# A change to a kernel

A Trainium2 kernel in raw Bass. Each change is traced through the code before it is run; then its result is given, and at the end why.

## The inputs

From the reference program:

~~~python
kernel_name = 'mk_decoder_preln_d1_seqx_r8_9d40ed'
~~~

The reference program's inputs, by name, type and shape:

~~~text
x: float32 [4, 512, 128]
ctx_1024: float32 [4, 77, 128]
L0_attn_w_norm_in: float32 [128]
L0_attn_conv_w: float32 [128, 4]
L0_attn_conv_b: float32 [128]
L0_attn_wq: float32 [128, 512]
L0_attn_wk: float32 [128, 512]
L0_attn_wv: float32 [128, 1024]
L0_attn_w_out: float32 [1024, 128]
L0_attn_w_spike: float32 [128, 512]
L0_attn_w_au: float32 [128, 64]
L0_attn_b_au: float32 [64]
L0_attn_w_ad: float32 [64, 512]
L0_attn_b_ad: float32 [512]
L0_attn_alpha_spike: float32 [1, 8, 64]
L0_attn_w_beta: float32 [128, 8]
L0_attn_b_beta: float32 [8]
L0_attn_beta_spike: float32 [1, 8, 64]
L0_attn_w_hn: float32 [8, 128]
L0_attn_w_u1: float32 [128, 64]
L0_attn_b_u1: float32 [64]
L0_attn_w_u2: float32 [64, 128]
L0_attn_b_u2: float32 [128]
L0_attn_w_ffn: float32 [128]
L0_attn_w_ff1: float32 [128, 512]
L0_attn_w_ff3: float32 [128, 512]
L0_attn_w_ff2: float32 [512, 128]
L0_xattn_Wq: float32 [128, 1024]
L0_xattn_bq: float32 [1024]
L0_xattn_Wk: float32 [128, 1024]
L0_xattn_bk: float32 [1024]
L0_xattn_Wv: float32 [128, 1024]
L0_xattn_bv: float32 [1024]
L0_xattn_Wo: float32 [1024, 128]
L0_xattn_bo: float32 [128]
L0_xattn_ln_gamma: float32 [128]
L0_xattn_ln_beta: float32 [128]
L0_ffn_k0: bool [256, 512]
L0_ffn_k1: bool [512, 512]
L0_ffn_k2: bool [512, 128]
L0_ffn_s0: float32 []
L0_ffn_s1: float32 []
L0_ffn_s2: float32 []
~~~

## The kernel

This version passes the check below. Parts that the changes do not touch are left out, as marked.

~~~python
from contextlib import ExitStack
import concourse.bass as bass
from concourse import mybir
P = 128
F32 = mybir.dt.float32
U32 = mybir.dt.uint32
U8 = mybir.dt.uint8
ACT = mybir.ActivationFunctionType
ALU = mybir.AluOpType
AX = mybir.AxisListType
VEC = {}
_at = 0
# ... lines 13 to 18 left out
NVEC = _at
def decoder_kernel(nc, x, ctx_in, vec_in, wq, wk, w_spike, wv, w_out, w_au, w_ad, w_beta, w_u1, w_u2,
                   w_ff1, w_ff3, w_ff2, Wq, Wk, Wv, Wo, k0, k1, k2, out):
    B, T, D = x.shape
    TOK = B * T
    NT = TOK // P
    DK, DV = 64, 128
    HP = wq.shape[1] // P
    C = 64
    NC = T // C
    LEVELS = 6
# ... lines 30 to 33 left out
    S = ctx_in.shape[1]
# ... lines 35 to 37 left out
    with ctx:
        def sb(name, shape, dt=F32):
            return ctx.enter_context(nc.sbuf_tensor(name, shape, dt))
        def sem(name):
            return ctx.enter_context(nc.semaphore(name))
        banks = ctx.enter_context(nc.psum_tensor("banks", [P, 8 * 512], F32))
        bank = [banks[:, 512 * i:512 * i + 512] for i in range(8)]
# ... lines 45 to 47 left out
        aT, bT = gates[:, 0], gates[:, 1]
        zT = sb("zT", [P, TOK])
        hT = sb("hT", [P, TOK])
        wv_sb = sb("wv_sb", [P, HP, 2, DV])
# ... lines 52 to 54 left out
        bdones = sb("bdones", [P, P])
# ... lines 56 to 76 left out
        wad_sb = region([HP, P])
        wbeta_rep = region([HP, 2, DK])
        bspike_bd = region([HP, P])
        auT_all = region([TOK])
# ... lines 81 to 83 left out
        NQK = 2 * HP
        GROUPS = 4
        ROWS = P // GROUPS
        NPAIR = T // P
# ... lines 88 to 108 left out
        half = sb("half", [P, NT])
# ... lines 110 to 147 left out
        bc_mm, qk_ok = sem("bc_mm"), sem("qk_ok")
        charged, fired = sem("charged"), sem("fired")
        NQ_ALL = NQK * NPAIR
# ... lines 151 to 158 left out
        def charge(ve, t):
# ... lines 160 to 162 left out
            ve.scalar_tensor_tensor(mem[:, :, t], neg_mem, -0.9, mem[:, :, t], ALU.mult, ALU.add).then_inc(charged, 1)
# ... lines 164 to 178 left out
        W = C // 2
        beta_ring = spare_region([2, HP, TOK // NC])
        EA = spare_region([3, LEVELS + 1, HP, C])
        spk = spare_region([2, B * C])
        zal = spare_region([B * C])
        used[0] = h0_at
        al0 = region([B * C])
        be0 = region([B * C])
        Z = region([LEVELS - 1, HP, C])
        X = region([HP, C])
        assert used[0] <= au_at
        used[0] = au_at
        KS = region([2, HP, C])
# ... lines 192 to 195 left out
        XT = region([2, HP, C])
        assert used[0] <= wqk_at
        used[0] = wqk_at
        KSn = region([2, HP, C])
        res = region([HP, DV])
        assert used[0] <= sq_at
        used[0] = sq_at
        KQ = region([4, 2, HP, C])
# ... lines 204 to 206 left out
        U = region([HP, DV])
        On = region([HP, DV])
        used[0] = prologue_end
        late_mask = region([LEVELS, W])
        eye = region([C])
        ms = mom[:, 0:4, 0:HP]
        def paired(k):
# ... lines 214 to 220 stand in the diff
        zeroed, cleared = sem("zeroed"), sem("cleared")
        folded = sem("folded")
        kq_ok = sem("kq_ok")
# ... lines 224 to 229 left out
        e_ok = sem("e_ok")
        x_init = sem("x_init")
        x0_mm, x0_ok = sem("x0_mm"), sem("x0_ok")
        z_mm, z_ok = sem("z_mm"), sem("z_ok")
        x_mm, x_ok = sem("x_mm"), sem("x_ok")
        xt_mm, xt_ok = sem("xt_mm"), sem("xt_ok")
        ksn_mm, ksn_ok = sem("ksn_mm"), sem("ksn_ok")
        res_mm, res_ok = sem("res_mm"), sem("res_ok")
        u_mm, u_ok = sem("u_mm"), sem("u_ok")
# ... lines 239 to 244 stand in the diff
        s_dec, s_mm, s_ok = sem("s_dec"), sem("s_mm"), sem("s_ok")
        yout_mm, yout_ok = sem("yout_mm"), sem("yout_ok")
        ROUNDS = NC * B
        NKQ = LEVELS + 1
        NKS = LEVELS
        NTOT = LEVELS - 1
        NINV = LEVELS - 1
        NX = NINV - 1
        NZERO = 6
        NFOLD = LEVELS + 1
        head_rows = [slice(C * par, C * par + C) for par in range(2)]
        def first_half(t, l):
            return t.rearrange("p a (j s t) -> p a j s t", s=2, t=1 << l)[:, :, :, 0, :]
# ... lines 258 to 272 stand in the diff
                self.it, self.b = it, it % B
                self.tok = slice(self.b * T + c * C, self.b * T + c * C + C)
                self.c = c
                self.two, self.three, self.four = it % 2, it % 3, it % 4
                self.chunk = slice(self.b * C, self.b * C + C)
        class Gate:
            def __init__(self, n):
                self.n, self.c, self.hp, self.two = n, n // HP, n % HP, n % 2
            def tokens(self, t):
                return t.rearrange("p (b t) -> p b t", b=B)[:, :, self.c * C:self.c * C + C]
        def by_chunk(t):
            return t.rearrange("p (b t) -> p b t", b=B)
        GATES = NC * HP
        QUARTER = C // HP
# ... lines 287 to 296 left out
        with nc.Block() as block:
            @block.sync
            def _(sp):
# ... lines 300 to 316 left out
            def _(gp):
# ... lines 318 to 321 left out
                gp.memset(half[:, :], -0.5).then_inc(consts, 1)
                gp.memset(h0T[:, :, 0:PAD], 0.0).then_inc(consts, 1)
                gp.memset(mean_w[:, :], 1.0 / D).then_inc(consts, 1)
                gp.memset(bdones[:, :], 1.0).then_inc(consts, 1)
# ... lines 326 to 339 left out
                def scales(first, n, done):
                    cols = slice(first * B, (first + n) * B)
                    gp.wait_ge(mean_ok, first + n)
                    gp.wait_ge(ss_ok, first + n)
# ... lines 344 to 346 left out
                    gp.tensor_tensor(inv_std[:, cols], spread_eps[:, cols], half[:, cols], ALU.pow).then_inc(st, 1)
                    gp.wait_ge(st, done + 2)
                    gp.tensor_tensor(total[:, cols], square_sum[:, cols], inv_std[:, cols], ALU.mult).then_inc(st, 1)
                    gp.wait_ge(st, done + 3)
                    gp.tensor_tensor(total[:, cols], total[:, cols], inv_std[:, cols], ALU.mult).then_inc(st, 1)
# ... lines 352 to 355 left out
                    gp.tensor_tensor(r2[:, cols], spread_eps[:, cols], half[:, cols], ALU.pow).then_inc(st, 1)
                    gp.wait_ge(st, done + 6)
                    gp.tensor_tensor(rr[:, cols], inv_std[:, cols], r2[:, cols], ALU.mult).then_inc(st, 1)
                    gp.wait_ge(st, done + 7)
                    gp.tensor_tensor(bh[:, cols], neg_mean[:, cols], rr[:, cols], ALU.mult).then_inc(std_ok, 1)
                    gp.tensor_tensor(bz[:, cols], neg_mean[:, cols], inv_std[:, cols], ALU.mult).then_inc(std_ok, 1)
# ... lines 362 to 365 left out
                gp.wait_ge(masks, 2 + 3 * LEVELS)
                gp.memset(wad_sb[R:P], 0.0).then_inc(padded, 1)
                gp.wait_ge(padded, 1)
                gp.memset(auT_all[R:P], 0.0).then_inc(padded, 1)
# ... lines 370 to 373 left out
                for par in range(2):
                    gp.tensor_copy(pick[:, ROWS + par:ROWS + par + 1], bdones[:, C * par:C * par + 1]).then_inc(pick_ok, 1)
# ... lines 376 to 378 left out
                gp.memset(EA, 0.0).then_inc(cleared, 1)
                gp.wait_ge(cleared, 1)
                gp.wait_ge(folded, NFOLD)
                for slot in range(3):
                    gp.tensor_copy(EA[:, slot, 0], eye.unsqueeze(1).broadcast_to([P, HP, C])).then_inc(zeroed, 1)
                gp.wait_ge(h_ok, NPAIR)
                gp.memset(Z, 0.0).then_inc(zeroed, 1)
# ... lines 386 to 389 left out
                def keys(n):
                    if n.it >= 2:
                        gp.wait_ge(ksn_mm, n.it - 1)
                    gp.wait_ge(beta_ok, (n.c + 1) * HP)
                    gp.wait_ge(qk_ok, NQK * (n.c // 2 + 1))
                    gp.tensor_tensor(KS[:, n.two], kT[:, :, n.tok], beta_ring[:, n.c % 2, :, n.chunk], ALU.mult)\
                        .then_inc(keys_ok, 1)
                def products(n):
# ... lines 398 to 401 left out
                    gp.wait_ge(alpha_ok, (n.c + 1) * HP)
                    a = aT[:, :, n.tok].rearrange("p a (j s) -> p a j s", s=2)
                    gp.tensor_tensor(tot_of[1], a[:, :, :, 0], a[:, :, :, 1], ALU.mult).then_inc(tot_ok, 1)
# ... lines 405 to 412 left out
                    gp.tensor_tensor(decay[:, n.b, :], tot_of[NTOT][:, :, 0], tot_of[NTOT][:, :, 1],
                                     ALU.mult).then_inc(dec_ok, 1)
                def root(n):
                    gp.wait_ge(o_sq, n.it + 1)
                    gp.tensor_tensor(ms[:, 0, :], ms[:, 0, :], ms[:, 3, :], ALU.add).then_inc(ms_ok, 1)
# ... lines 418 to 427 left out
            def _(ve):
                def row_sums(k):
                    ve.wait_ge(x_loaded[k], 16)
                    ve.tensor_reduce(of_pair(total, k), x_in(k), AX.X, ALU.add).then_inc(sum_done, 1)
                    ve.wait_ge(sum_done, k + 1)
                    ve.tensor_scalar(of_pair(neg_mean, k), of_pair(total, k), -1.0 / D, None, ALU.mult).then_inc(mean_ok, 1)
# ... lines 434 to 437 left out
                def keep_au(k):
                    ve.wait_ge(au_sg, k + 1)
                    ve.scalar_tensor_tensor(in_pair(auT, k), by_batch(bank[AU_BANK][0:R, :]), v("b_au", 0, R),
                                            by_batch(au_sig[:, k % 2]), ALU.add, ALU.mult).then_inc(au_ok, 1)
# ... lines 442 to 446 left out
                def invert(n):
# ... lines 448 to 450 left out
                    ve.tensor_scalar(nrm_e, nrm, 1e-6, None, ALU.add).then_inc(nrm_add, 1)
                    ve.wait_ge(nrm_add, n + 1)
                    ve.reciprocal(nrm_e, nrm_e).then_inc(nrm_inv, 1)
                def scale(k, j):
                    ve.wait_ge(bc_mm, 2 * k + j // GROUPS + 1)
                    ve.wait_ge(raw_ok, k * NQK + j + 1)
                    ve.tensor_tensor(qk_dst(j, k), qk_dst(j, k), by_batch(bank[spread_bank(k, j % GROUPS)]), ALU.mult)\
                        .then_inc(qk_ok, 1)
# ... lines 459 to 461 left out
                def scale_key(n):
                    ve.wait_ge(alpha_ok, (n.c + 1) * HP)
# ... lines 464 to 467 left out
                def scale_query(n):
                    ve.tensor_tensor(KQ[:, n.four, 1], qT[:, :, n.tok], aT[:, :, n.tok], ALU.mult).then_inc(kq_ok, 1)
                def prefix(n, l):
                    ve.wait_ge(lvl_mm, n.it * LEVELS + l + 1)
# ... lines 472 to 481 left out
                    ve.tensor_tensor(second, second, by, ALU.mult).then_inc(kq_ok, 1)
                def suffix(n, l):
                    first = first_half(KS[:, n.two], l)
                    ve.wait_ge(lvl_mm, n.it * LEVELS + l + 1)
# ... lines 486 to 492 left out
                    ve.tensor_tensor(first, first, by, ALU.mult).then_inc(ks_ok, 1)
                def diagonal(n):
# ... lines 495 to 497 left out
                    ve.tensor_tensor(EA[:, n.three, LEVELS], diag_out, eye.unsqueeze(1).broadcast_to([P, HP, C]), ALU.mult)\
                        .then_inc(aq_ok, 1)
                    ve.wait_ge(aq_ok, n.it + 1)
                def keep(n, l):
                    late = late_mask[:, l].rearrange("p (j t) -> p j t", t=1 << l).bitcast(U32).unsqueeze(1).unsqueeze(1)\
                        .broadcast_to([P, 2, HP, W >> l, 1 << l])
                    pair = EA[:, n.three].rearrange("p e a t -> p e (a t)")[:, l:LEVELS + 1:LEVELS - l]
                    kept = pair.rearrange("p x (a j s t) -> p x a j s t", a=HP, s=2, t=1 << l)[:, :, :, :, 1]
                    if l:
                        ve.wait_ge(e_ok, n.it * LEVELS + l)
                    ve.copy_predicated(kept, late, level_out(l).rearrange("p a x j t -> p x a j t")).then_inc(e_ok, 1)
# ... lines 509 to 515 stand in the diff
                    ve.tensor_tensor(at_, at_, packed(psXT, l), ALU.add).then_inc(xt_ok, 1)
                def update(n, half):
                    ve.wait_ge(s_dec, n.it + 1)
                    ve.wait_ge(s_mm, n.it + 1)
                    heads = slice(2 * half, 2 * half + 2)
                    ve.tensor_tensor(state[:, n.b, heads, :], state[:, n.b, heads, :], value_out[:, heads], ALU.add)\
                        .then_inc(s_ok, 1)
                def spikes(g):
                    ve.wait_ge(fired, (g.c + 1) * C + 1)
                    if g.n >= 2:
                        ve.wait_ge(beta_mm, g.n - 1)
                    ve.tensor_scalar(by_chunk(spk[:, g.two]), g.tokens(aT[:, g.hp]), 1.0, None, ALU.is_gt)\
                        .then_inc(spk_ok, 1)
                def drive(g):
                    ve.wait_ge(ab_mm, g.n + 1)
                    ve.wait_ge(spk_ok, g.n + 1)
                    if g.n:
                        ve.wait_ge(al0_ok, g.n)
                    ve.scalar_tensor_tensor(zal, spk[:, g.two], v("alpha_spike", g.hp), psG[:, 0:B * C],
# ... lines 535 to 548 stand in the diff
                        ve.tensor_scalar(wout_sb[:, h, :], wout_sb[:, h, :], v("w_hn", h), None, ALU.mult)\
                            .then_inc(wout_ok, 1)
                def spike(t, h):
# ... lines 552 to 555 left out
                def body(prev, cur, nxt, aft, aft2, gate, gate_old, scan, ramp):
                    for l in range(1, NINV + 1):
# ... lines 558 to 562 left out
                        spike(scan, h)
                        if nxt and l < NINV:
                            add_x(nxt, l)
# ... lines 566 to 571 stand in the diff
                        spike(scan, h + 3)
                        if aft:
                            suffix(aft, l)
                        spike(scan, h + 4)
                        if aft:
                            keep(aft, l)
                        spike(scan, h + 5)
                        if l == 1 and gate:
                            spikes(gate)
                        if l == 2 and gate_old:
# ... lines 582 to 597 stand in the diff
                    spike(scan, 6 * NINV + 1)
# ... lines 599 to 604 stand in the diff
                    row_sums(k)
                ve.memset(neg_mem, 0.0).then_inc(fired, 1)
                ve.wait_ge(vec_in_ok, 16)
# ... lines 608 to 611 left out
                for hp in range(HP):
                    ve.tensor_scalar(bspike_bd[:, hp, :], bdones[:, :], v("beta_spike", hp), None, ALU.mult)\
                        .then_inc(gate_w, 1)
                ve.wait_ge(masks, 2 + 3 * LEVELS)
                for l in range(LEVELS):
                    halves = mask[:, l, :].rearrange("p (x j s t) -> p x j s t", x=2, s=2, t=1 << l)[:, :, :, 1, :]
                    ve.tensor_tensor(late_mask[:, l].rearrange("p (j t) -> p j t", t=1 << l), halves[:, 0], halves[:, 1],
                                     ALU.add).then_inc(folded, 1)
                ve.wait_ge(eye_ok, 1)
                ve.tensor_tensor(eye, ident[:, 0:C], ident[:, C:2 * C], ALU.add).then_inc(folded, 1)
                ve.wait_ge(folded, NFOLD)
                first = [Gate(g) for g in range(HP)]
# ... lines 624 to 675 left out
            def _(pe):
# ... lines 677 to 683 left out
                def turn_z(k):
                    pe.wait_ge(zn_ok, k + 1)
                    pe.wait_ge(qk_ok, NQK)
# ... lines 687 to 702 left out
                def drive_in(n):
                    pe.wait_ge(h_ok, n // HP + 1)
                    if n >= HP:
                        pe.wait_ge(qk_ok, NQK)
# ... lines 707 to 727 left out
                def sum_squares(k, h):
# ... lines 729 to 735 left out
                    for g, rows in enumerate(group_rows):
                        last = pe.matmul(bank[SS_BANK][rows, :], pick[:, at:at + ROWS], sq_buf[:, GROUPS * h + g, :],
                                         start=k <= 1 and h == 0, stop=k in (0, NPAIR - 1) and h == 1, skip_group_check=True)
                    last.then_inc(ss_mm, 1)
                def spread_norm(k, h):
# ... lines 741 to 748 left out
                    pe.wait_ge(sq_ok, NQ_ALL if k else NQK)
                    if k or h:
                        pe.wait_ge(qk_ok, k * NQK + GROUPS * h)
                    at = DK * norm_row(k, h)
                    for g, rows in enumerate(group_rows):
# ... lines 754 to 760 stand in the diff
                        pe.wait_ge(folded, NFOLD)
                        pe.wait_ge(sd_ok, NSD)
                        pe.wait_ge(qk_ok, NQK)
                    pe.wait_ge(kq_ok, n.it * NKQ + l + 1)
                    if l == 0:
                        pe.wait_ge(keys_ok, n.it + 1)
                    else:
                        pe.wait_ge(ks_ok, n.it * NKS + l)
                    if n.it or l:
# ... lines 770 to 792 stand in the diff
                    if n.it >= 2:
                        pe.wait_ge(s_ok, (n.it - 1) * 2)
                        pe.wait_ge(s_mm, n.it - 1)
                    for head in crossed:
                        (rows, hp), (to, a) = from_head(*head), to_time(*head)
                        last = pe.matmul(ksn_out[to, a], KS[rows, n.two, hp], eye[rows], start=True, stop=True)
                    last.then_inc(ksn_mm, 1)
                def make_z(n, l):
                    pe.wait_ge(e_ok, n.it * LEVELS + l + 1)
                    if n.it == 0 and l == 1:
                        pe.wait_ge(qk_ok, NQ_ALL)
                    if l == 1:
# ... lines 805 to 832 stand in the diff
                    pe.wait_ge(ksn_ok, min(n.it + 2, ROUNDS))
# ... lines 834 to 855 stand in the diff
                    if swap:
                        pe.wait_ge(o_half, n.it + 1)
                    elif n.it:
                        pe.wait_ge(yout_ok, n.it * 2)
                    for s in range(2):
                        for par in range(2):
                            hp = 2 * ((par + swap) % 2) + s
                            (rows, hp), (to, a) = from_head(par, hp), to_time(par, hp)
# ... lines 864 to 869 stand in the diff
                        pe.wait_ge(au_ok, NPAIR)
# ... lines 871 to 878 stand in the diff
                    if g.n == 0:
                        pe.wait_ge(gate_w, 1 + HP)
                    pe.matmul(psG[:, 0:B * C], wbeta_rep[:, g.hp].rearrange("p a b -> p (a b)"), g.tokens(hT[:, :]),
                              start=True, stop=False, skip_group_check=True)
                    pe.matmul(psG[:, 0:B * C], bspike_bd[:, g.hp, :], spk[:, g.two],
                              start=False, stop=True, skip_group_check=True).then_inc(beta_mm, 1)
                def read_chunk(n):
# ... lines 886 to 902 stand in the diff
                    pe.wait_ge(on_ok, n.it + 1)
                    for a in range(HP):
                        last = pe.transpose(turned[:, a, :], On[:, a, :], ident[:, :])
                    last.then_inc(yout_mm, 1)
                def body(prev, cur, nxt, aft, aft2, gate, gate_old, scan, ramp):
                    for l in range(1, NINV + 1):
# ... lines 909 to 914 left out
                        if nxt:
                            make_z(nxt, l)
                        if l == 1 and gate_old:
                            beta_sums(gate_old)
                        if l == 2 and nxt:
                            turn_ks(nxt)
                        if cur:
# ... lines 922 to 925 left out
                            if l == 5:
                                read_state(cur, 0)
                                write_state(cur)
# ... lines 929 to 944 stand in the diff
                        read_chunk(cur)
                    if aft2:
                        level(aft2, 0)
                first = [Gate(g) for g in range(HP)]
                pe.wait_ge(eye_ok, 1)
                for _ in range(7):
# ... lines 951 to 968 left out
                project(6, 2)
                sum_squares(0, 0)
# ... lines 971 to 987 stand in the diff
                beta_sums(first[2])
# ... lines 989 to 994 stand in the diff
                project(21, 4)
                sum_squares(2, 1)
# ... lines 997 to 1006 left out
            def _(ac):
# ... lines 1008 to 1043 left out
                def keep_z(k):
                    ac.wait_ge(zn_mm, k + 1)
                    ac.copy(in_pair(zT[:, :], k), by_batch(bank[6 + k % 2])).then_inc(zT_ok, 1)
# ... lines 1047 to 1051 left out
                def keep_drive(n):
                    ac.wait_ge(sd_mm, n + 1)
                    ac.mul(in_pair(aT[:, n % HP], n // HP), by_batch(bank[drive_bank(n)]), 2.0).then_inc(sd_ok, 1)
# ... lines 1055 to 1059 left out
                def keep_qk(n, count=1):
                    for m in range(n, n + count):
# ... lines 1062 to 1065 left out
                        ac.copy(qk_dst(j, k), by_batch(bank[project_bank(m)])).then_inc(raw_ok, 1)
# ... lines 1067 to 1069 left out
                def norm_root(n):
                    ac.wait_ge(ss_mm, (2, 2 * NPAIR)[n])
                    if n:
                        ac.wait_ge(nrm_add, n)
# ... lines 1074 to 1080 stand in the diff
                        ac.wait_ge(cleared, 2)
# ... lines 1082 to 1088 stand in the diff
                def keep_ks(n):
                    ac.wait_ge(ksn_mm, n.it + 1)
                    ac.copy(KSn[:, n.two], ksn_out).then_inc(ksn_ok, 1)
# ... lines 1092 to 1098 left out
                def keep_res(n):
                    ac.wait_ge(res_mm, n.it + 1)
                    ac.copy(res, value_out).then_inc(res_ok, 1)
                def keep_u(n):
                    ac.wait_ge(u_mm, n.it + 1)
                    ac.copy(U, value_out).then_inc(u_ok, 1)
# ... lines 1105 to 1119 left out
                def soft_alpha(g):
                    ac.wait_ge(zal_ok, g.n + 1)
                    if g.n:
                        ac.wait_ge(alpha_ok, g.n)
                    ac.activation(al0, zal, ACT.Sigmoid, bias=v("b_ad", g.hp)).then_inc(al0_ok, 1)
                def soft_beta(g):
                    ac.wait_ge(beta_mm, g.n + 1)
                    if g.n:
                        ac.wait_ge(beta_ok, g.n)
                    ac.activation(be0, psG[:, 0:B * C], ACT.Sigmoid, bias=v("b_beta", g.hp)).then_inc(be0_ok, 1)
# ... lines 1130 to 1168 left out
                first = [Gate(g) for g in range(HP)]
# ... lines 1170 to 1255 left out
        sq, cen, gate, y1, n0, x1, n1 = [region([T]) for _ in range(7)]
# ... lines 1257 to 1296 left out
        with nc.Block() as block:
            @block.sync
            def _(sp):
# ... lines 1300 to 1323 left out
            def _(gp):
                gp.memset(KB, 0.0).then_inc(kb_zero, 1)
                gp.wait_ge(tw, TW_SIGN)
                gp.tensor_scalar(w0_sb, k0_sb, 2.0, -1.0, ALU.mult, ALU.add).then_inc(signs, 1)
                gp.tensor_scalar(w1_sb, k1_sb, 2.0, -1.0, ALU.mult, ALU.add).then_inc(signs, 1)
                gp.tensor_scalar(w2_sb, k2_sb, 2.0, -1.0, ALU.mult, ALU.add).then_inc(signs, 1)
                gp.wait_ge(signs, 3)
                gp.tensor_tensor(w0_sb[:, 0], w0_sb[:, 0], w0_sb[:, 1], ALU.subtract).then_inc(signs, 1)
                gp.tensor_scalar(s0x2, v("s0"), 2.0, None, ALU.mult).then_inc(signs, 1)
                gp.tensor_scalar(s1x2, v("s1"), 2.0, None, ALU.mult).then_inc(signs, 1)
                gp.tensor_tensor(centre_w, ident[:, :], mean_w[:, :], ALU.subtract).then_inc(signs, 1)
                def root(b, k):
                    gp.wait_ge(n_eps, b * NORMS + k + 1)
                    gp.tensor_tensor(stat[:, 1], stat[:, 0], half[:, 0:NTB], ALU.pow).then_inc(n_rs, 1)
# ... lines 1338 to 1350 left out
            def _(pe):
# ... lines 1352 to 1408 left out
                def feed_forward(b):
# ... lines 1410 to 1420 left out
                    for f in range(FT):
                        pe.wait_ge(ff_ok, b * FT + f + 1)
                        pe.matmul(bank[0][:, :], wff2_sb[:, f, :], FH[:, f, :], start=f == 0, stop=False,
                                  skip_group_check=True)
# ... lines 1425 to 1470 left out
                def weigh(b, n):
# ... lines 1472 to 1478 left out
                    for h in range(XH):
                        a, par = h // 2, h % 2
# ... lines 1481 to 1607 left out
            def _(ac):
# ... lines 1609 to 1612 left out
                def keep_centred(b, k):
# ... lines 1614 to 1620 left out
                    ac.copy(cen, bank[2][:, :]).then_inc(cen_out, 1)
# ... lines 1622 to 1624 left out
                def front_gate(b):
# ... lines 1626 to 1628 left out
                    ac.activation(gate, bank[5][:, :], ACT.Sigmoid, bias=v("b_u2")).then_inc(gate_ok, 1)
# ... lines 1630 to 1653 left out
                def keep_values(b):
                    ac.wait_ge(vb_mm, b + 1)
                    for j in range(2):
                        ac.copy(VB[:, j * 512:(j + 1) * 512], (bank[2], bank[7])[j][0:S, :]).then_inc(vb_ok, 1)
# ... lines 1658 to 1675 left out
                def keep_row(b):
# ... lines 1677 to 1679 left out
                    ac.copy(y_t, bank[3][:, :]).then_inc(row_out, 1)
                ac.wait_ge(kb_zero, 1)
                for b in range(B + 1):
# ... lines 1683 to 1685 left out
                    if b == 0:
                        ac.wait_ge(ctx_mm, 1)
                        ac.copy(ctxT, bank[0][:, 0:B * S].rearrange("p (b s) -> p b s", b=B)).then_inc(ctx_ok, 1)
# ... lines 1689 to 1702 left out
                    if now:
                        if b:
                            ac.wait_ge(vb_mm, b)
                        ac.copy(cb, ctxT[:, b]).then_inc(cb_ok, 1)
# ... lines 1707 to 1737 left out
            def _(ve):
                def factors(b, k):
                    ve.wait_ge(n_mm, b * NORMS + k + 1)
                    ve.tensor_scalar(stat[:, 0], bank[3][:, 0:NTB], EPS[k], None, ALU.add).then_inc(n_eps, 1)
# ... lines 1742 to 1744 left out
                def front_act(b):
                    ve.wait_ge(u1_sig, b + 1)
                    ve.scalar_tensor_tensor(u1_act, bank[5][0:R, :], v("b_u1", 0, R), u1_gate,
                                            ALU.add, ALU.mult).then_inc(u1_ok, 1)
                def front_y1(b):
                    ve.wait_ge(gate_ok, b + 1)
                    ve.wait_ge(at_mm, b + 1)
                    ve.tensor_tensor(gate, gate, bank[4][:, :], ALU.mult).then_inc(gated, 1)
                    ve.wait_ge(gated, b + 1)
                    ve.tensor_tensor(y1, gate, zT[:, row(b)], ALU.add).then_inc(y1_ok, 1)
                def add_attention(b):
                    ve.wait_ge(wo_mm, b + 1)
                    ve.scalar_tensor_tensor(ao, bank[0][:, :], v("bo"), n1, ALU.add, ALU.add).then_inc(wo_ok, 1)
                def after_attention(b):
# ... lines 1759 to 1764 left out
                    ve.scalar_tensor_tensor(x2, n2, v("ln_beta"), x1, ALU.add, ALU.add).then_inc(x2_ok, 1)
                    factors(b, 3)
                    ve.tensor_tensor(n3, cen, bank[3][:, :], ALU.mult).then_inc(n_out, 1)
                def feed_forward(b):
                    factors(b, 0)
                    ve.scalar_tensor_tensor(n0, y1, v("w_ffn"), bank[3][:, :], ALU.mult, ALU.mult).then_inc(n_out, 1)
# ... lines 1771 to 1780 left out
                def less_max(b, n):
# ... lines 1782 to 1784 left out
                    for j, (a0, na) in enumerate(NP3):
                        heads = slice(2 * a0, 2 * (a0 + na))
                        ps = bank[4 + j][:, 0:2 * na * S].rearrange("p (h s) -> p h s", s=S)
# ... lines 1788 to 1842 left out
def pack_vectors(a, np):
    rows = {
        "conv_w": a["L0_attn_conv_w"], "conv_b": a["L0_attn_conv_b"][:, None],
        "w_norm": a["L0_attn_w_norm_in"][:, None], "b_ad": a["L0_attn_b_ad"].reshape(-1, P).T,
        "alpha_spike": a["L0_attn_alpha_spike"].reshape(-1, P).T,
        "beta_spike": a["L0_attn_beta_spike"].reshape(-1, P).T,
        "b_au": a["L0_attn_b_au"][:, None], "b_u1": a["L0_attn_b_u1"][:, None],
# ... lines 1850 to 1858 left out
    packed = np.zeros((P, NVEC), np.float32)
# ... lines 1860 to 1883 left out
~~~

## The check

Each version is built for the chip and then run in the instruction-level simulator with its race detector on. The run must end, and the outputs must be finite and agree with the reference within bounds. A version can fail by a data race, a semaphore race, a deadlock, NaN or inf, wrong values, a read of memory that it has not written, or a refusal by the build. The simulator fills memory that was never written with NaN and refuses most reads of bytes that still belong to an earlier tile.

## Change 1, to the kernel above

~~~diff
--- before.py
+++ after.py
@@ -214,7 +214,9 @@
             return banks[:, k * 512:(k + 2) * 512].rearrange("p (a n) -> p a n", a=HP)
         psL, psR = paired(0), paired(2)
         psG = bank[5]
-        psZX, psXT = bank[6], bank[7]
+        psZX = paired(6)
+        psZX_half = psZX[:, :, 0:W]
+        psXT = psG[:, B * C:B * C + HP * W].rearrange("p (a n) -> p a n", a=HP)
         diag_out, level_at = psL[:, :, 0:C], psL[:, :, C:2 * C]
         value_out, ksn_out = psR[:, :, 0:DV], psR[:, :, DV:DV + C]
         o_out = turned = bank[4].rearrange("p (a n) -> p a n", a=HP)
@@ -239,6 +241,7 @@
         o_half, o_old = sem("o_half"), sem("o_old")
         spk_ok = sem("spk_ok")
         ab_mm, zal_ok, al0_ok, alpha_ok = sem("ab_mm"), sem("zal_ok"), sem("al0_ok"), sem("alpha_ok")
+        count_mm = sem("count_mm")
         beta_mm, be0_ok, beta_ok = sem("beta_mm"), sem("be0_ok"), sem("beta_ok")
         o_mm, o_sq = sem("o_mm"), sem("o_sq")
         ms_ok, rr_ok, on_ok = sem("ms_ok"), sem("rr_ok"), sem("on_ok")
@@ -258,15 +261,38 @@
         def second_half(t, l):
             return t.rearrange("p a (j s t) -> p a j s t", s=2, t=1 << l)[:, :, :, 1, :]
         def packed(ps, l):
-            return ps[:, 0:HP * W].rearrange("p (a j t) -> p a j t", a=HP, t=1 << l)
+            return ps.rearrange("p a (j t) -> p a j t", t=1 << l)
         def level_out(l):
             return level_at.rearrange("p a (x j t) -> p a x j t", x=2, t=1 << l)
-        x0_out = psZX[:, 0:HP * C].rearrange("p (a t) -> p a t", a=HP)
+        x0_out = psZX[:, :, 0:C]
+        def counts(g):
+            if g.n <= HP:
+                return psG[:, B * C:2 * B * C]
+            return psL[:, 0:2, 2 * C:4 * C]
+        def counts_as(g, t):
+            return t if g.n <= HP else t.rearrange("p (a n) -> p a n", a=2)
+        def counts_by_chunk(g):
+            if g.n <= HP:
+                return by_chunk(counts(g))
+            return counts(g).rearrange("p a (x t) -> p a x t", x=2)
+        def by_chunk_as(g, t):
+            return t if g.n <= HP else t.rearrange("p (a x) t -> p a x t", x=2)
+        straight = [(par, 2 * t + s) for par in range(2) for t in range(2) for s in range(2)]
         crossed = [(par, 2 * ((par + swap) % 2) + s) for s in range(2) for swap in range(2) for par in range(2)]
         def from_head(par, hp):
             return head_rows[par], hp
         def to_time(par, hp):
             return head_rows[hp // 2], 2 * par + hp % 2
+        def at_level(par, hp):
+            return head_rows[hp // 2], 2 * par + (hp // 2 + hp) % 2
+        def at_x(par, hp):
+            return head_rows[hp // 2], 2 * (hp % 2) + par
+        def at_z(par, hp):
+            return head_rows[hp % 2], 2 * (hp // 2) + par
+        def at_xt(par, hp):
+            return head_rows[hp % 2], 2 * ((hp // 2 + hp) % 2) + par
+        def at_res(par, hp):
+            return head_rows[hp % 2], 2 * par + hp // 2
         class Round:
             def __init__(self, it):
                 c = it // B
@@ -509,7 +535,7 @@
                 def add_x(n, l):
                     ve.wait_ge(x_mm, n.it * NX + l)
                     at_ = first_half(X, l)
-                    ve.tensor_tensor(at_, at_, packed(psZX, l), ALU.add).then_inc(x_ok, 1)
+                    ve.tensor_tensor(at_, at_, packed(psZX_half, l), ALU.add).then_inc(x_ok, 1)
                 def add_xt(n, l):
                     ve.wait_ge(xt_mm, n.it * NINV + l)
                     at_ = second_half(XT[:, n.two], l)
@@ -535,14 +561,15 @@
                                             ALU.mult, ALU.add).then_inc(zal_ok, 1)
                 def alpha(g):
                     ve.wait_ge(al0_ok, g.n + 1)
-                    ve.scalar_tensor_tensor(g.tokens(aT[:, g.hp]), by_chunk(psG[:, B * C:2 * B * C]), 0.0, by_chunk(al0),
-                                            ALU.is_equal, ALU.max).then_inc(alpha_ok, 1)
+                    ve.wait_ge(count_mm, g.n + 1)
+                    ve.scalar_tensor_tensor(by_chunk_as(g, g.tokens(aT[:, g.hp])), counts_by_chunk(g), 0.0,
+                                            by_chunk_as(g, by_chunk(al0)), ALU.is_equal, ALU.max).then_inc(alpha_ok, 1)
                 def beta(g):
                     ve.wait_ge(be0_ok, g.n + 1)
                     if g.c >= 2:
                         ve.wait_ge(keys_ok, (g.c - 1) * B)
-                    ve.scalar_tensor_tensor(beta_ring[:, g.c % 2, g.hp], psG[:, B * C:2 * B * C], 0.0, be0,
-                                            ALU.is_gt, ALU.mult).then_inc(beta_ok, 1)
+                    ve.scalar_tensor_tensor(counts_as(g, beta_ring[:, g.c % 2, g.hp]), counts(g), 0.0,
+                                            counts_as(g, be0), ALU.is_gt, ALU.mult).then_inc(beta_ok, 1)
                 def scale_out():
                     ve.wait_ge(wout_ld, 16)
                     for h in range(2 * HP):
@@ -566,6 +593,8 @@
                         spike(scan, h + 1)
                         if nxt:
                             add_xt(nxt, l)
+                        if l == 4 and gate:
+                            drive(gate)
                         spike(scan, h + 2)
                         if aft:
                             prefix(aft, l)
@@ -582,16 +611,12 @@
                             beta(gate_old)
                         if l == 3 and aft2:
                             scale_key(aft2)
-                        if l == 4 and gate:
-                            drive(gate)
                         if l == 4 and aft2:
                             scale_query(aft2)
                     spike(scan, 6 * NINV)
                     if cur:
                         update(cur, 0)
                         update(cur, 1)
-                    if gate:
-                        alpha(gate)
                     if aft2:
                         prefix(aft2, 0)
                         suffix(aft2, 0)
@@ -599,6 +624,8 @@
                     if aft2:
                         diagonal(aft2)
                         keep(aft2, 0)
+                    if gate:
+                        alpha(gate)
                     if cur and cur.it == ROUNDS - 2:
                         scale_out()
                 for k in range(NPAIR):
@@ -754,7 +781,11 @@
                         last = pe.matmul(bank[spread_bank(k, g)][:, :], spread[rows, at:at + 2 * DK],
                                          nrm_e[rows, :], start=True, stop=True)
                     last.then_inc(bc_mm, 1)
-                def level(n, l):
+                def level(n, l, gate=None, gate_old=None):
+                    if l == 1 and gate_old:
+                        pe.wait_ge(alpha_ok, gate_old.n + 1)
+                    if l == 3 and gate_old:
+                        pe.wait_ge(beta_ok, gate_old.n + 1)
                     if n.it == 0 and l == 0:
                         pe.wait_ge(zeroed, NZERO)
                         pe.wait_ge(cleared, 2)
@@ -770,23 +801,24 @@
                         pe.wait_ge(e_ok, n.it * LEVELS + l)
                     if l == 0:
                         for head in crossed:
-                            (rows, hp), (to, a) = from_head(*head), to_time(*head)
+                            (rows, hp), (to, a) = from_head(*head), at_level(*head)
                             pe.matmul(diag_out[to, a], KS[rows, n.two, hp], qT[rows, hp, n.tok],
                                       start=True, stop=True)
                     late = KQ[:, n.four].rearrange("p x a (j s t) -> p a x j s t", s=2, t=1 << l)[:, :, :, :, 1, :]
                     for head in crossed:
-                        (rows, hp), (to, a) = from_head(*head), to_time(*head)
+                        (rows, hp), (to, a) = from_head(*head), at_level(*head)
                         last = pe.matmul(level_out(l)[to, a], KS[rows, n.two, hp], late[rows, hp],
                                          start=True, stop=True)
                     last.then_inc(lvl_mm, 1)
                 def turn_start(n):
                     if n.it == 0:
                         pe.wait_ge(sd_ok, NSD)
+                        pe.wait_ge(qk_ok, NQ_ALL)
                     pe.wait_ge(x_init, n.it + 1)
                     pe.wait_ge(x_ok, n.it * NX)
-                    for hp in range(HP):
-                        for rows in head_rows:
-                            last = pe.matmul(x0_out[rows, hp], XT[rows, n.two, hp], eye[rows], start=True, stop=True)
+                    for head in crossed:
+                        (rows, a), (to, q) = at_xt(*head), at_x(*head)
+                        last = pe.matmul(x0_out[to, q], XT[rows, n.two, a], eye[rows], start=True, stop=True)
                     last.then_inc(x0_mm, 1)
                 def turn_ks(n):
                     pe.wait_ge(ks_ok, (n.it + 1) * NKS)
@@ -805,28 +837,32 @@
                         pe.wait_ge(x0_ok, n.it + 1)
                     else:
                         pe.wait_ge(x_ok, n.it * NX + l - 1)
-                    for hp in range(HP):
-                        for rows in head_rows:
-                            last = pe.matmul(packed(psZX, l)[rows, hp], EA[rows, n.three, l, hp], first_half(X, l)[rows, hp],
-                                             start=True, stop=True)
+                    for head in crossed:
+                        (rows, a), (_, q), (to, z) = at_level(*head), at_x(*head), at_z(*head)
+                        last = pe.matmul(packed(psZX_half, l)[to, z], EA[rows, n.three, l, a], first_half(X, l)[rows, q],
+                                         start=True, stop=True)
                     last.then_inc(z_mm, 1)
                 def make_x(n, l):
                     pe.wait_ge(z_ok, n.it * NINV + l)
                     if l >= 2:
                         pe.wait_ge(xt_ok, n.it * NINV + l - 1)
-                    for hp in range(HP):
-                        for rows in head_rows:
-                            last = pe.matmul(packed(psZX, l)[rows, hp], XT[rows, n.two, hp],
-                                             first_half(Z[:, l - 1], l)[rows, hp], start=True, stop=True)
+                    for head in crossed:
+                        (rows, a), (_, z), (to, q) = at_xt(*head), at_z(*head), at_x(*head)
+                        last = pe.matmul(packed(psZX_half, l)[to, q], XT[rows, n.two, a],
+                                         first_half(Z[:, l - 1], l)[rows, z], start=True, stop=True)
                     last.then_inc(x_mm, 1)
-                def make_xt(n, l):
+                def make_xt(n, l, gate, gate_old):
+                    if l == 1 and gate_old:
+                        pe.wait_ge(be0_ok, gate_old.n + 1)
+                    if l == 5 and gate:
+                        pe.wait_ge(zal_ok, gate.n + 1)
                     pe.wait_ge(z_ok, n.it * NINV + l)
                     if n.it or l >= 2:
                         pe.wait_ge(xt_ok, n.it * NINV + l - 1)
-                    for hp in range(HP):
-                        for rows in head_rows:
-                            last = pe.matmul(packed(psXT, l)[rows, hp], Z[rows, l - 1, hp],
-                                             second_half(XT[:, n.two], l)[rows, hp], start=True, stop=True)
+                    for head in straight:
+                        (rows, a), (_, z) = at_xt(*head), at_z(*head)
+                        last = pe.matmul(packed(psXT, l)[rows, a], Z[rows, l - 1, z],
+                                         second_half(XT[:, n.two], l)[rows, a], start=True, stop=True)
                     last.then_inc(xt_mm, 1)
                 def values(n):
                     pe.wait_ge(s_ok, n.it * 2)
@@ -834,22 +870,22 @@
                     for par in range(2):
                         for half, to in enumerate(head_rows):
                             pe.matmul(value_out[to, 2 * par:2 * par + 2], hT[:, n.tok],
-                                      wv_sb[:, 2 * half:2 * half + 2, par, :], start=True, stop=False,
+                                      wv_sb[:, half:HP:2, par, :], start=True, stop=False,
                                       skip_group_check=True)
                 def correct(n):
                     pe.wait_ge(kq_ok, (n.it + 1) * NKQ)
                     for head in crossed:
-                        (rows, hp), (to, a) = from_head(*head), to_time(*head)
+                        (rows, hp), (to, a) = from_head(*head), at_res(*head)
                         last = pe.matmul(value_out[to, a], KQ[rows, n.four, 0, hp],
                                          state[rows, n.b, hp, :], start=False, stop=True, skip_group_check=True)
                     last.then_inc(res_mm, 1)
                 def solve(n):
                     pe.wait_ge(res_ok, n.it + 1)
                     pe.wait_ge(xt_ok, (n.it + 1) * NINV)
-                    for hp in range(HP):
-                        for rows in head_rows:
-                            last = pe.matmul(value_out[rows, hp], XT[rows, n.two, hp], res[rows, hp, :],
-                                             start=True, stop=True)
+                    for head in crossed:
+                        (rows, a), (_, r), (to, q) = at_xt(*head), at_res(*head), at_x(*head)
+                        last = pe.matmul(value_out[to, q], XT[rows, n.two, a], res[rows, r, :],
+                                         start=True, stop=True)
                     last.then_inc(u_mm, 1)
                 def read_state(n, swap):
                     pe.wait_ge(kq_ok, (n.it + 1) * NKQ)
@@ -864,6 +900,11 @@
                             last = pe.matmul(o_out[to, a], KQ[rows, n.four, 1, hp], state[rows, n.b, hp, :],
                                              start=s == 0 and not swap, stop=False, skip_group_check=True)
                     last.then_inc(o_old if swap else o_half, 1)
+                def spike_counts(g):
+                    if g.n:
+                        pe.wait_ge(beta_ok, g.n)
+                    pe.wait_ge(spk_ok, g.n + 1)
+                    pe.matmul(counts(g), bdones[:, :], counts_as(g, spk[:, g.two]), start=True, stop=True).then_inc(count_mm, 1)
                 def spike_sums(g):
                     pe.wait_ge(spk_ok, g.n + 1)
                     if g.n == 0:
@@ -871,8 +912,7 @@
                         pe.wait_ge(padded, 2)
                     if g.n:
                         pe.wait_ge(beta_ok, g.n)
-                    pe.matmul(psG[:, 0:B * C], wad_sb[:, g.hp, :], g.tokens(auT_all), start=True, stop=True)
-                    pe.matmul(psG[:, B * C:2 * B * C], bdones[:, :], spk[:, g.two], start=True, stop=True)\
+                    pe.matmul(psG[:, 0:B * C], wad_sb[:, g.hp, :], g.tokens(auT_all), start=True, stop=True)\
                         .then_inc(ab_mm, 1)
                 def beta_sums(g):
                     pe.wait_ge(alpha_ok, g.n + 1)
@@ -886,17 +926,17 @@
                     pe.wait_ge(e_ok, (n.it + 1) * LEVELS)
                     pe.wait_ge(o_old, n.it + 1)
                     pe.wait_ge(u_ok, n.it + 1)
-                    for hp in range(HP):
-                        for rows in head_rows:
-                            last = pe.matmul(o_out[rows, hp], EA[rows, n.three, LEVELS, hp], U[rows, hp, :],
-                                             start=False, stop=True, skip_group_check=True)
+                    for head in straight:
+                        (rows, o), (_, a), (_, q) = to_time(*head), at_level(*head), at_x(*head)
+                        last = pe.matmul(o_out[rows, o], EA[rows, n.three, LEVELS, a], U[rows, q, :],
+                                         start=False, stop=True, skip_group_check=True)
                     last.then_inc(o_mm, 1)
                 def write_state(n):
                     pe.wait_ge(ksn_ok, n.it + 1)
                     pe.wait_ge(u_ok, n.it + 1)
                     for head in crossed:
-                        (to, hp), (rows, a) = from_head(*head), to_time(*head)
-                        last = pe.matmul(value_out[to, hp], KSn[rows, n.two, a], U[rows, a, :],
+                        (to, hp), (rows, a), (_, q) = from_head(*head), to_time(*head), at_x(*head)
+                        last = pe.matmul(value_out[to, hp], KSn[rows, n.two, a], U[rows, q, :],
                                          start=True, stop=True)
                     last.then_inc(s_mm, 1)
                 def turn_out(n):
@@ -929,16 +969,20 @@
                                 read_state(cur, 1)
                         if nxt and l < NINV:
                             make_x(nxt, l)
+                        if l == 4 and gate and gate.n <= HP:
+                            spike_counts(gate)
+                        if l == 4 and gate:
+                            spike_sums(gate)
                         if nxt:
-                            make_xt(nxt, l)
+                            make_xt(nxt, l, gate, gate_old)
                         if aft:
-                            level(aft, l)
+                            level(aft, l, gate, gate_old)
+                        if l == 4 and gate and gate.n > HP:
+                            spike_counts(gate)
                         if l == 3 and cur:
                             correct(cur)
                         if l == 3 and prev:
                             turn_out(prev)
-                        if l == 3 and gate:
-                            spike_sums(gate)
                     if aft:
                         turn_start(aft)
                     if cur:
@@ -971,17 +1015,20 @@
                 gate_in(3)
                 sum_squares(0, 1)
                 project(8, 2)
+                spike_counts(first[0])
                 spike_sums(first[0])
                 project(10, 1)
                 spread_norm(0, 0)
                 beta_sums(first[0])
                 project(11, 2)
+                spike_counts(first[1])
                 spike_sums(first[1])
                 spread_norm(0, 1)
                 project(13, 1)
                 beta_sums(first[1])
                 sum_squares(1, 0)
                 project(14, 2)
+                spike_counts(first[2])
                 spike_sums(first[2])
                 turn_z(0)
                 turn_z(1)
@@ -989,6 +1036,7 @@
                 sum_squares(1, 1)
                 turn_z(2)
                 turn_z(3)
+                spike_counts(first[3])
                 spike_sums(first[3])
                 project(16, 5)
                 sum_squares(2, 0)
@@ -1074,7 +1122,7 @@
                     ac.activation(nrm, bank[SS_BANK][:, :], ACT.Sqrt).then_inc(nrm_ok, 1)
                 def copy_z(n, l):
                     ac.wait_ge(z_mm, n.it * NINV + l)
-                    ac.copy(first_half(Z[:, l - 1], l), packed(psZX, l)).then_inc(z_ok, 1)
+                    ac.copy(first_half(Z[:, l - 1], l), packed(psZX_half, l)).then_inc(z_ok, 1)
                 def start_xt(n):
                     if n.it == 0:
                         ac.wait_ge(zeroed, NZERO)
@@ -1082,7 +1130,11 @@
                     ac.wait_ge(e_ok, n.it * LEVELS + 1)
                     if n.it >= 2:
                         ac.wait_ge(u_mm, n.it - 1)
-                    ac.copy(XT[:, n.two], EA[:, n.three, 0]).then_inc(x_init, 1)
+                    a = EA[:, n.three, 0].rearrange("p (r s) t -> p s r t", s=2)
+                    ac.copy(XT[:, n.two, 0:2], a[:, 0])
+                    for rows, other in (head_rows, head_rows[::-1]):
+                        last = ac.copy(XT[other, n.two, 2:4], a[rows, 1])
+                    last.then_inc(x_init, 1)
                 def copy_start(n):
                     ac.wait_ge(x0_mm, n.it + 1)
                     ac.copy(X, x0_out).then_inc(x0_ok, 1)
~~~

### Trace

**Step 1. The diff, hunk by hunk.**
- PSUM names: `psZX` becomes `paired(6)` (banks 6 and 7). `psXT` moves into bank 5 at columns `B*C` to `B*C+HP*W`.
- New semaphore `count_mm`.
- `packed`, `x0_out`, `counts*`, `straight` and the maps `at_level`, `at_x`, `at_z`, `at_xt`, `at_res`.
- VectorE: `add_x` reads `psZX_half`. `alpha` waits `count_mm`; `alpha` and `beta` read `counts(g)`. `drive` moves before `prefix(aft,4)`, and `alpha` after `keep(aft2,0)`.
- PE: `level` gains `alpha_ok` and `beta_ok` waits; `turn_start` gains `qk_ok`; `make_xt` gains `be0_ok` and `zal_ok`. The matmul loops follow the new maps, `spike_counts` is split from `spike_sums`, and both are placed at l == 4. Setup calls are added.
- ScalarE: `copy_z` reads `psZX_half`; `start_xt` uses three copies and increments only on the last.

**Step 2. Sizes.** `counts` maps B*C elements onto 2 × 2C, so B = 4 and B*C = 256. `paired(k)` gives four 256-column blocks, with a = 0,1 in the first bank and a = 2,3 in the second. `psXT` covers columns 256:384 of bank 5. Late counts cover columns 128:256 and 384:512 of bank 0, each beside the diag and level columns.

**Step 3. Do the maps agree for a head?** Head (par 1, hp 2) has EA at rows 1, column 3. The odd-block copy sends EA[rows 1, 3] to XT rows 0, column 3; `at_xt` gives rows hp%2 = 0, column 2*1+1 = 3. Head (0,3) has EA rows 1, column 0 and XT rows 1, column 0; `at_xt` gives rows 1, column 0. For `make_z`, `at_level` and `at_x` both give rows hp//2. `make_x` and `make_xt` take rows hp%2 for both operands. `solve` pairs XT rows hp%2 with res rows hp%2, and `wv_sb[:, half:HP:2, par]` puts hp = half and half+2 at columns 2par and 2par+1, which is `at_res`. `read_chunk` and `write_state` use hp//2 for both operands. The numbers stay right.

**Step 4. Do row tiles meet in a bank?** For `at_x` the output bank is 6 + hp%2 and the row tile is hp%2. For `at_z` the bank is 6 + hp//2 and the row tile is hp//2. Bank 6 thus always sees row tile 0 and bank 7 row tile 1. psL and `correct` have bank index = par = row tile. `solve` and `write_state` match as well. `make_xt` and `read_chunk` keep output rows equal to input rows. No row-tile conflict arises from these maps.

**Step 5. Bank 5, now shared with psXT.** At l = 4, `spike_sums` follows `make_x(nxt,4)`, whose wait `xt_ok >= it*5+3` ends the read by `add_xt(3)`. `drive` follows `add_xt(nxt,4)`, so `make_xt(4)` has finished. `make_xt(5)` waits `zal_ok`. `make_xt(1)` waits `be0_ok`, after ScalarE has read bank 5. `beta_sums` waits `alpha_ok`, which VectorE gives after its last `add_xt`. These pairs are ordered even where columns are disjoint.

**Step 6. Early counts overlap psXT columns.** Only g.n <= 4 uses psG. `level(...,3)` waits `beta_ok >= gate_old.n+1`, 5 for gate 4. Whether `nxt` is still absent then depends on the unprinted schedule. The `alpha_ok` need of `scale_key` is consistent with gate = cur.it + 7, which would put round 0's `make_xt` in a body whose gate_old is 5. That fits, but the call lines are left out.

**Step 7. Late counts in bank 0, for gate 7 and a round aft = 2 as an example.** PE runs `level(aft,4)`, whose last matmul raises `lvl_mm` to 2*6+5 = 17. Next comes `spike_counts(gate)`, with waits `beta_ok >= 7` and `spk_ok >= 8`. The first was already met for `spike_sums`, the second by `spikes(gate)` at l = 1. Neither concerns level 4 of round 2.
VectorE meanwhile passes `lvl_mm >= 17` in `prefix`, then runs `suffix` and `keep(aft,4)`, which reads `level_out(4)`, columns 64:128 of each block in banks 0 and 1, all partitions.

**Step 8. Does anything order that read against the counts matmul?** PE waits for `e_ok` of level 4 only in `level(aft,5)`, after the counts matmul. VectorE waits for `count_mm` only in `alpha`, after `keep(aft2,0)`. `lvl_mm` 17 is raised before the counts matmul completes. `drive` waits `ab_mm`, from an earlier PE instruction. The printed waits leave the PE write and the VectorE read in bank 0 unordered, across all four quadrants. Bytes are disjoint, but the Trainium skill's PSUM page says TensorE writing and VectorE reading one bank and quadrant together collide even at disjoint columns. Hidden lines inside `prefix` and `suffix` are unchanged, so they cannot wait on the new `count_mm`.

**Step 9. Other bank 0 pairs.** `alpha` reads bank 0 after `keep(aft2,0)`, and the next PE write, `level(aft,1)`, waits `alpha_ok`. `beta` follows `keep(aft,2)` and `level(aft,3)` waits `beta_ok`. These are closed, which leaves step 8 as the exception.

**Step 10. `start_xt`.** Two copies have no increment and PE waits `x_init` from the third. The ScalarE queue is strict FIFO, but the Trainium skill does not say outright that a later ACTIVATE's completion covers an earlier one's write. This is a smaller doubt. Shifting between rows 0:64 and 64:128 starts both sides on quadrants.

**Step 11. Banks 6 and 7 at start and deadlock.** `turn_start(0)` now waits `qk_ok >= NQ_ALL`, covering VectorE's `scale` reads. `make_z(l+1)` waits `x_ok`, and `make_xt(5)` waits `z_ok` before the next `turn_start`. `make_xt(1)` needs `soft_beta` before any ScalarE work fed by later PE instructions; ScalarE's body order is left out. VectorE's `drive`, `beta` and `alpha` all precede the PE waits they feed. No printed cycle appears. `count_mm` rises by one per gate, in order.

**Step 12. Operands.** `psL[:,0:2,2C:4C]` lies in one bank with 256 outputs, matching spk as [P,2,128]. The `alpha` views are all [P,2,2,64].

**Step 13. Weighing.** Head maps and most bank guards hold. The fault found is the counts matmul in bank 0, first at gate 5, unordered with `keep(aft,4)`. Timing may keep the two apart, so this is possible on some schedules rather than certain; an ordering-based detector should report a bank conflict. The forecast is a data race.

Verdict before the run: it fails with a data race (chance of passing: 42 in 100).

### Result

The version failed with a data race.

~~~text
PsumBankConflict: PSUM bank conflict (core 0): DVE READ(banks) and the earlier PE WRITE(banks) both use PSUM bank 0, partitions 0-31, and nothing orders them: the earlier instruction is PE instruction #241 and engine DVE is only synchronized with PE instructions through #240.
Prior Instruction I-6645 :  PE Matmult wait:S[spk_ok]>=6 out=[dt.float32@banks_set+128:[[4096, 128], [256, 2], [1, 128]]] in=[dt.float32@gates_set+15872:[[16384, 128], [1, 256]], dt.float32@bdones_set:[[128, 128], [1, 128]]] start_tensor_calc=True stop_tensor_calc=True tile_size=(128, 128) tile_position=(0, 0)  update:S[count_mm]++1
Current Instruction I-1798 : DVE CopyPredicated wait:S[e_ok]>=4 out=[dt.float32@gates_set+11280:[[16384, 128], [512, 2], [32, 8], [1, 16]]] in=[dt.uint32@work_set+13654:[[13800, 128], [0, 2], [0, 4], [1, 32]], dt.float32@banks_set+64:[[4096, 128], [32, 2], [256, 4], [1, 32]]]  update:S[e_ok]++1
~~~

## Trying a fix

Step 8 found this. `spk_ok` >= 6 marks gate 5's `spike_counts`, PE #241, writing bank 0 from column 128. The CopyPredicated waiting `e_ok` >= 4 is `keep` of round 0, level 4. A repair must hold the matmul until that read's increment, `e_ok` 5.

~~~diff
--- before.py
+++ after.py
@@ -979,4 +979,6 @@
                             level(aft, l, gate, gate_old)
                         if l == 4 and gate and gate.n > HP:
+                            if aft:
+                                pe.wait_ge(e_ok, aft.it * LEVELS + l + 1)
                             spike_counts(gate)
                         if l == 3 and cur:
~~~

The late counts now start after `keep(aft, 4)` has read bank 0; `level(aft, 5)` follows on PE, and `keep(aft, 5)` needs its `lvl_mm`. No cycle should arise: `drive(gate)` needs only the earlier `spike_sums`, and `keep(aft, 4)` needs `level(aft, 4)`, already issued. The run stopped in round 0, so later bank 5 traffic, ScalarE's left-out order against the `be0_ok` wait, and the uncounted copies in `start_xt` remain untested. Passing is more likely than not. Chance of passing: 73 in 100.

The patched version passed the check.

The pass confirms that the wait orders the read before the counts matmul and that nothing hangs in the simulator; the patched version was not run on a chip. The patch cures the fault and gives up the counts running beside `keep(aft, 4)`. "A repair must hold the matmul" is too strong: order before the read also serves. "needs only the earlier `spike_sums`" omits `spk_ok` and `al0_ok`. The argument against a cycle also rested on the left-out lines of `prefix`, `suffix` and `spike`, which VectorE runs before `keep(aft, 4)`.

## Why change 1 failed

The Trainium skill's PSUM page gives the deciding rule: two engines on one bank and quadrant must be ordered, even at disjoint columns. Before the change the counts went to `psG`, bank 5, and `level(aft,5)`, the next level to write bank 0, waited for that keep's `e_ok` first. A chip has the same missing order and could raise `PSUM_COLLISION` with wrong data if the accesses overlap in time.

The trace in hindsight. Steps 7 and 8 decided it, and step 13 named the first gate rightly.

Step 12 is false in "The `alpha` views are all [P,2,2,64]": for gates 0 to 4 `by_chunk_as` returns `t` unchanged, giving [P,4,64]. Both forms are consistent.

Step 6 rested on left-out schedule lines, and step 11 partly on ScalarE's left-out body order. The patched version completes, so step 11's deadlock doubt is settled for the simulator. The two copies of step 10 without an increment remain in the patched version, and the check accepts them.

To carry over. When a matmul output is moved into a PSUM bank that another engine reads, check every matmul issued after the semaphore that releases that reader. Where it touches the bank and quadrant of that read, waits must order it before or after the read, even if the columns are disjoint: for example a wait on the read's completion, a wait by the reader on the matmul's own increment, or a place before the releasing matmul with earlier reads waited for. The same holds for another engine's writes.
